# A change to a kernel

A Trainium2 kernel in Tile for eight cores. Each change is traced through the code before it is run; then its result is given, and at the end why.

## The inputs

From the reference program:

~~~python
kernel_name = 'mk_flamingo_gated_d1_seqx_r4_59f8c8'
~~~

The reference program's inputs, by name, type and shape, before any split over the cores:

~~~text
x: bfloat16 [16, 112, 512]
ctx_1024: bfloat16 [16, 375, 256]
g_xattn: bfloat16 [1]
g_ffn: bfloat16 [1]
L0_xattn_Wq: bfloat16 [512, 512]
L0_xattn_bq: bfloat16 [512]
L0_xattn_Wk: bfloat16 [256, 512]
L0_xattn_bk: bfloat16 [512]
L0_xattn_Wv: bfloat16 [256, 512]
L0_xattn_bv: bfloat16 [512]
L0_xattn_Wkv_dca: bfloat16 [256, 1024]
L0_xattn_bkv_dca: bfloat16 [1024]
L0_xattn_qn_w: bfloat16 [32]
L0_xattn_qn_b: bfloat16 [32]
L0_xattn_kn_w: bfloat16 [32]
L0_xattn_kn_b: bfloat16 [32]
L0_xattn_kn_dca_w: bfloat16 [32]
L0_xattn_kn_dca_b: bfloat16 [32]
L0_xattn_Wo: bfloat16 [512, 512]
L0_xattn_bo: bfloat16 [512]
L0_ffn_Wg: bfloat16 [2, 512]
L0_ffn_W0a: bfloat16 [1024, 512]
L0_ffn_b0a: bfloat16 [1024]
L0_ffn_W0b: bfloat16 [512, 1024]
L0_ffn_b0b: bfloat16 [512]
L0_ffn_W1a: bfloat16 [1024, 512]
L0_ffn_b1a: bfloat16 [1024]
L0_ffn_W1b: bfloat16 [512, 1024]
L0_ffn_b1b: bfloat16 [512]
~~~

## The kernel

This version passes the check below. Parts that the changes do not touch are left out, as marked.

~~~python
import numpy as np
import ml_dtypes
from concourse import mybir
import concourse.bass as bass
BF = mybir.dt.bfloat16
F32 = mybir.dt.float32
I32 = mybir.dt.int32
ACT = mybir.ActivationFunctionType
ALU = mybir.AluOpType
AX = mybir.AxisListType
ENG = mybir.EngineType
ALL = ("core_a", "core_b", "hbm")
SCALE = 32 ** -0.5
NM, ND, NK = 359, 16, 375
SAFE = 69.0
def input_shard_spec():
    return {
        "x": (ALL, None, None),
        "ctx_1024": (ALL, None, None),
        "L0_ffn_W0a": (ALL, None),
        "L0_ffn_W1a": (ALL, None),
        "L0_ffn_W0b": (None, ALL),
        "L0_ffn_W1b": (None, ALL),
    }
def constants():
    p = np.arange(128)
    ident = np.eye(128)
    jm = (p[:, None] // 32 == p[None, :] // 32) / 32.0
    cm = ident - jm
    jc = np.zeros((128, 4, 128))
# ... lines 31 to 40 left out
    cs = np.concatenate([sa.reshape(128, 512), sb.reshape(128, 512)], 1)
    return [a.astype(ml_dtypes.bfloat16) for a in (ca, jc.reshape(128, 512), cs)]
def kernel(tc, ins, outs):
    nc = tc.nc
    out = outs[0]
    V, S, G, T = nc.vector, nc.scalar, nc.gpsimd, nc.tensor
# ... lines 47 to 49 left out
    cb_d = nc.inline_tensor(cb_np, name="cb_d")
# ... lines 51 to 55 left out
    ):
        def sm(dt=F32):
            return smp.tile([128, 512 if dt == F32 else 1024], dt, name="smt", tag="sm")
        S.preload_act_table_set("natural_log_exp_and_others")
        xs = wp.tile([112, 2, 512], BF, name="xs")
        cs = wp.tile([128, 2, 3, 256], BF, name="cs")
        x, ctx = ins["x"], ins["ctx_1024"]
        ca = wp.tile([128, 256], BF, name="ca")
        wq = wp.tile([128, 4, 512], BF, name="wq")
        wkv = wp.tile([128, 2, 16, 2, 32], BF, name="wkv")
        wkvf = wkv[:].rearrange("p k h t d -> p k (h t d)")
        wd = wp.tile([128, 2, 1024], BF, name="wd")
        wo = wp.tile([128, 4, 512], BF, name="wo")
        cbt = wp.tile([128, 512], BF, name="cbt")
        sab = wp.tile([128, 2, 4, 128], BF, name="sab")
        fa = wp.tile([128, 2, 512], BF, name="fa")
        fb = wp.tile([128, 2, 4, 128], BF, name="fb")
        bb = wp.tile([112, 3, 512], BF, name="bb")
        wg = wp.tile([112, 2, 512], BF, name="wg")
        R0 = wp.tile([128, 128], BF, name="R0")
        R1 = wp.tile([128, 128], BF, name="R1")
        R2 = wp.tile([128, 128], BF, name="R2")
        R = wp.tile([128, 128], BF, name="R")
        warm = wp.tile([128, 512], BF, name="warm")
# ... lines 80 to 84 left out
        def keep_busy(n):
            for _ in range(n):
                for i in range(2):
                    T.matmul(sm()[:], warm[:, 0:128], warm[:], start=True, stop=True)
        kn = lambda a: a.rearrange("(k p) n -> p k n", p=128)
        rows = lambda nm: ins[nm].rearrange("(a p) -> a p", p=128)
        def kvbias(q, dst, r0, nm, t):
            v = ins[nm].rearrange("(a g t d) -> a g t d", a=2, g=4, t=2)
            q.dma_start(out=dst[r0:r0 + 2, :].rearrange("a (g d) -> a g d", g=4), in_=v[:, :, t, :])
        last = {}
        gb = wp.tile([112, 2], BF, name="gb")
        nc.sync.dma_start(out=xs[:], in_=x.rearrange("b s d -> s b d"))
        nc.scalar.dma_start(out=ca[:], in_=ca_d[:, :])
        kvbias(nc.scalar, R0, 0, "L0_xattn_bk", 0)
        kvbias(nc.scalar, R0, 2, "L0_xattn_bv", 0)
        nc.gpsimd.dma_start(out=R1[0:4, :], in_=rows("L0_xattn_bq"))
        nc.gpsimd.dma_start(out=R1[4:12, :], in_=rows("L0_xattn_bkv_dca"))
        for i, nm in enumerate(("L0_xattn_qn_b", "L0_xattn_qn_w", "L0_xattn_kn_w", "L0_xattn_kn_dca_w")):
            nc.gpsimd.dma_start(out=R2[i:i + 1, :].rearrange("a (g d) -> a g d", g=4),
                                in_=ins[nm][:].unsqueeze(0).unsqueeze(0).to_broadcast([1, 4, 32]))
        nc.sync.dma_start(out=cs[:, 0, 0:2, :], in_=ctx[0, 0:256].rearrange("(j p) d -> p j d", p=128))
        nc.sync.dma_start(out=cs[:119, :, 2, :], in_=ctx[:, 256:375].rearrange("b p d -> p b d"))
        nc.sync.dma_start(out=wkvf[:, :, 0:512], in_=kn(ins["L0_xattn_Wk"]))
        nc.sync.dma_start(out=wkvf[:, :, 512:1024], in_=kn(ins["L0_xattn_Wv"]))
        for i in range(2):
            nc.sync.dma_start(out=wq[:, :, 256 * i:256 * i + 256], in_=kn(ins["L0_xattn_Wq"])[:, :, 256 * i:256 * i + 256])
        nc.sync.dma_start(out=wd[:, :, 0:512], in_=kn(ins["L0_xattn_Wkv_dca"])[:, :, 0:512])
        nc.sync.dma_start(out=cbt[:], in_=cb_d[:, :])
        nc.sync.dma_start(out=gb[:, 0:1], in_=ins["g_xattn"][:].unsqueeze(0).to_broadcast([112, 1]))
        nc.sync.dma_start(out=gb[:, 1:2], in_=ins["g_ffn"][:].unsqueeze(0).to_broadcast([112, 1]))
        nc.sync.dma_start(out=cs[:, 1, 0:2, :], in_=ctx[1, 0:256].rearrange("(j p) d -> p j d", p=128))
        kvbias(nc.gpsimd, R, 16, "L0_xattn_bk", 1)
        kvbias(nc.gpsimd, R, 18, "L0_xattn_bv", 1)
        nc.gpsimd.dma_start(out=R[0:8, :], in_=rows("L0_ffn_b0a"))
        last["pool"] = nc.gpsimd.dma_start(out=R[8:16, :], in_=rows("L0_ffn_b1a"))
        nc.sync.dma_start(out=sab[:].rearrange("p a c n -> p (a c n)"), in_=sab_d[:, :])
        for e in (1, 0):
            nc.sync.dma_start(out=fa[:, e, :], in_=ins["L0_ffn_W%da" % e][:, :])
            nc.sync.dma_start(out=fb[:, e], in_=kn(ins["L0_ffn_W%db" % e]))
        nc.sync.dma_start(out=wd[:, :, 512:1024], in_=kn(ins["L0_xattn_Wkv_dca"])[:, :, 512:1024])
        nc.sync.dma_start(out=wg[:], in_=ins["L0_ffn_Wg"][:, :].unsqueeze(0).to_broadcast([112, 2, 512]))
        nc.sync.dma_start(out=wo[:], in_=kn(ins["L0_xattn_Wo"]))
        for i, nm in enumerate(("L0_xattn_bo", "L0_ffn_b0b", "L0_ffn_b1b")):
            nc.sync.dma_start(out=bb[:, i, :], in_=ins[nm][:].unsqueeze(0).to_broadcast([112, 512]))
        ident, cm = ca[:, 0:128], ca[:, 128:256]
        jc = cbt[:].rearrange("p (c h) -> p c h", c=4)
        mb = wp.tile([128, 4, 128], BF, name="mb")
        G.tensor_copy(mb[:].rearrange("p c (g d) -> p (c g) d", g=4), ident[:, 0:16].unsqueeze(2).to_broadcast([128, 16, 32]))
        eps = wp.tile([128, 2], F32, name="eps")
        V.memset(eps[:, 0:1], 1e-5)
        V.memset(eps[:, 1:2], 1e-6)
        nT = wp.tile([128, 2, 112], BF, name="nT")
        V.memset(nT[:], 0.0)
        mk = wp.tile([128, 2], F32, name="mk")
        va = wp.tile([128, 2, 2, 16, 66], BF, name="va")
        vb = wp.tile([128, 2, 16, 66], BF, name="vb")
# ... lines 141 to 146 left out
        for b in range(2):
            G.memset(va[:, b, :, :, 32:33], 1.0)
            G.memset(va[:, b, 0, :, 33:66], 0.0)
            G.tensor_copy(vb[:119, b, :, 32:33], mk[:119, 0:1].unsqueeze(2).to_broadcast([119, 16, 1]))
            G.tensor_copy(vb[:119, b, :, 65:66], mk[:119, 1:2].unsqueeze(2).to_broadcast([119, 16, 1]))
        half = wp.tile([112, 1], F32, name="half")
        G.memset(half[:], -0.5)
        pe = [wp.tile([128, 3, 4, 4, 128], BF, name="pe%d" % b) for b in range(2)]
        for b in range(2):
            G.memset(pe[b][:, :, :, :, 112:128], 0.0)
        tg = wp.tile([112, 2], F32, name="tg")
        dwg = wp.tile([112, 512], F32, name="dwg")
        def stats(src):
            st = tp.tile([112, 6], F32, name="st")
            V.bn_stats(st[:], src)
            mv = tp.tile([112, 2], F32, name="mv")
            V.bn_aggr(mv[:], st[:])
            return mv
        def normalise(src, mv, rs):
            xn = tp.tile([112, 512], BF, name="xn")
            V.tensor_scalar(out=xn[:], in0=src, scalar1=mv[:, 0:1], scalar2=rs, op0=ALU.subtract, op1=ALU.mult)
            return xn
        def transpose4(xn, p):
            pv = p[:, 0:448].rearrange("p (k q) -> p k q", k=4)
            for k in range(4):
                T.transpose(pv[:, k, :], xn[:, k * 128:(k + 1) * 128], ident[:112, :112])
            return pv
        xT = wp.tile([128, 4, 2, 112], BF, name="xT")
        cT = wp.tile([128, 2, 2, NK], BF, name="cT")
        def ctx_t(b, js):
            ps = [sm(BF) for d in range(2)]
            lo, hi = js[0] * 128, min(js[-1] * 128 + 128, NK)
            for j in js:
                n = 128 if j < 2 else 119
                for d in range(2):
                    T.transpose(ps[d][:, j * 128:j * 128 + n], cs[:n, b, j, d * 128:(d + 1) * 128], ident[:n, :n])
            def evac(copy):
                for d in range(2):
                    copy(cT[:, d, b, lo:hi], ps[d][:, lo:hi])
            return evac
        wk = wp.tile([128, 2, 512], BF, name="wk")
        wkm = wp.tile([128, 2, 16], F32, name="wkm")
        def sum_w(i):
            hs = slice(8 * i, 8 * i + 8)
            V.tensor_reduce(out=wkm[:, :, hs], in_=wkv[:, :, hs, 0, :], axis=AX.X, op=ALU.add)
        def centre_w(i):
            hs = slice(8 * i, 8 * i + 8)
            for k in range(2):
                V.scalar_tensor_tensor(out=wk[:, k, 256 * i:256 * i + 256].rearrange("p (h d) -> p h d", h=8),
                                       in0=wkm[:, k, hs].unsqueeze(2).to_broadcast([128, 8, 32]), scalar=-1.0 / 32,
                                       in1=wkv[:, k, hs, 0, :], op0=ALU.mult, op1=ALU.add)
        cb = wp.tile([128, 4], F32, name="cb")
        colk = wp.tile([128, 4], BF, name="colk")
        colb = wp.tile([128, 2, 24], BF, name="colb")
        bvs = wp.tile([128, 4], F32, name="bvs")
        wcol = wp.tile([128, 4], F32, name="wcol")
        flag = wp.tile([1, 1], I32, name="flag")
        fbias = wp.tile([128, 16], F32, name="fbias")
        def k_columns():
            pt = sm(BF)
            T.transpose(pt[:, 0:128], R0[:], ident)
            V.tensor_copy(colk[:], pt[:, 0:4])
        def k_bias():
            pt = sm()
            T.matmul(pt[:, 0:4], cm, colk[:], start=True, stop=True)
            V.tensor_copy(cb[:], pt[:, 0:4])
        def weight_columns():
            pt = sm(BF)
            T.transpose(pt[:, 0:128], R2[:], ident)
            yield
            V.tensor_copy(colb[:, 1, :], pt[:, 0:24])
            V.tensor_scalar(out=wcol[:, 0:2], in0=colb[:, 1, 0:2], scalar1=SCALE, scalar2=None, op0=ALU.mult)
            V.tensor_copy(wcol[:, 2:4], colb[:, 1, 2:4])
            V.tensor_mul(pr[:], colb[:, 1, 2:4].unsqueeze(1).to_broadcast([128, 2, 2]),
                         colb[:, 1, 0:2].unsqueeze(2).to_broadcast([128, 2, 2]))
            yield
        pr = wp.tile([128, 2, 2], BF, name="pr")
        bs = wp.tile([1, 6], F32, name="bs")
        def bound():
# ... lines 226 to 238 left out
            yield
            V.tensor_mul(flag[:], bs[:, 4:5], bs[:, 5:6])
            yield
        kka = [wp.tile([128, 4, 128], BF, name="kka%d" % b) for b in range(2)]
        kkb = [wp.tile([128, 4, NK - 128], BF, name="kkb%d" % b) for b in range(2)]
        qT = [wp.tile([128, 4, 112], BF, name="qT%d" % b) for b in range(2)]
        qraw = wp.tile([128, 4, 256], BF, name="qraw")
        qc = wp.tile([128, 4, 256], BF, name="qc")
        qsq = wp.tile([128, 4, 256], BF, name="qsq")
        qh = wp.tile([128, 2, 4, 112], BF, name="qh")
        rq = wp.tile([128, 256], BF, name="rq")
        kc = wp.tile([128, 2, 4, NM], BF, name="kc")
        ksq = wp.tile([128, 2, 4, NM], BF, name="ksq")
        rk = wp.tile([128, 2, NM], BF, name="rk")
        def rstd(dst, sq, n):
            pv = sm()
            for c in range(4):
                T.matmul(pv[:, 0:n], jc[:, c, :], sq[:, c, :], start=c == 0, stop=c == 3)
            yield
            lt = tp.tile([128, NM], F32, name="lt")
            S.activation(lt[:, 0:n], pv[:, 0:n], ACT.Ln, bias=eps[:, 1:2])
            S.activation(dst, lt[:, 0:n], ACT.Exp, scale=-0.5)
            yield
        def q_raw(h):
            p = sm().rearrange("p (k q) -> p k q", k=2)
            for i in range(2):
                c = 2 * h + i
                for d in range(4):
                    T.matmul(p[:, i, 0:224], wq[:, d, c * 128:(c + 1) * 128], xT[:, d].rearrange("p b q -> p (b q)"),
                             start=i == 0 and d == 0, stop=False)
                T.matmul(p[:, i, 0:224], R1[:], ident[:, c:c + 1].to_broadcast([128, 224]), start=False, stop=False)
            yield
            for i in range(2):
                c = 2 * h + i
                T.matmul(p[:, i, 224:256], R1[:], ident[:, 4 + c:5 + c].to_broadcast([128, 32]), start=False, stop=False)
                for d in range(2):
                    T.matmul(p[:, i, 224:256].rearrange("p (b q) -> p b q", b=2), wd[:, d, c * 128:(c + 1) * 128],
                             cT[:, d, :, NM:NK], start=False, stop=i == 1 and d == 1)
            yield
            (S.copy if h else V.tensor_copy)(qraw[:, 2 * h:2 * h + 2, :], p)
            yield
        def q_centre(h):
            p = sm()
            T.matmul(p[:], cm, qraw[:, 2 * h:2 * h + 2, :].rearrange("p a b -> p (a b)"), start=True, stop=True)
            flat = lambda t: t[:, 2 * h:2 * h + 2, :].rearrange("p a b -> p (a b)")
            if h:
                S.activation(flat(qsq), p[:], ACT.Square)
                return lambda: V.tensor_copy(flat(qc), p[:])
            S.copy(flat(qc), p[:])
            V.tensor_mul(flat(qsq), flat(qc), flat(qc))
        def q_scale(b):
            p = sm()[:, 0:448].rearrange("p (k q) -> p k q", k=4)
            for c in range(4):
                T.matmul(p[:, c, :], mb[:, c, :], rq[:, 112 * b:112 * b + 112], start=c == 0, stop=c == 3)
            def scale():
                V.scalar_tensor_tensor(out=qh[:, b], in0=qc[:, :, 112 * b:112 * b + 112], scalar=wcol[:, 1:2],
                                       in1=p, op0=ALU.mult, op1=ALU.mult)
                (G if b else V).tensor_scalar(out=qT[b][:], in0=qh[:, b], scalar1=wcol[:, 0:1], scalar2=None, op0=ALU.add)
            return scale
        def dca_scale():
            p = sm()[:, 0:128].rearrange("p (k q) -> p k q", k=4)
            for c in range(4):
                T.matmul(p[:, c, :], mb[:, c, :], rq[:, 224:256], start=c == 0, stop=c == 3)
            def scale():
                for b in range(2):
                    V.scalar_tensor_tensor(out=kkb[b][:, :, NM - 128:NK - 128], in0=qc[:, :, 224 + 16 * b:240 + 16 * b],
                                           scalar=wcol[:, 3:4], in1=p[:, :, 16 * b:16 * b + 16], op0=ALU.mult, op1=ALU.mult)
            return scale
        def k_raw(b, c, p, on_act):
            for d in range(2):
                T.matmul(p[:, 0:NM], wk[:, d, c * 128:(c + 1) * 128], cT[:, d, b, 0:NM], start=d == 0, stop=d == 1)
            yield
            if on_act:
                S.activation(kc[:, b, c, :], p[:, 0:NM], ACT.Identity, bias=cb[:, c:c + 1])
            else:
                V.tensor_scalar(out=kc[:, b, c, :], in0=p[:, 0:NM], scalar1=cb[:, c:c + 1], scalar2=None, op0=ALU.add)
            yield
        def k_sq(b, h, eng):
            eng.tensor_tensor(out=ksq[:, b, 2 * h:2 * h + 2], in0=kc[:, b, 2 * h:2 * h + 2, :],
                              in1=kc[:, b, 2 * h:2 * h + 2, :], op=ALU.mult)
        def k_scale_a(b):
            p = sm()[:, 0:512].rearrange("p (k q) -> p k q", k=4)
            for c in range(4):
                T.matmul(p[:, c, :], mb[:, c, :], rk[:, b, 0:128], start=c == 0, stop=c == 3)
            def scale():
                V.scalar_tensor_tensor(out=kka[b][:], in0=kc[:, b, :, 0:128], scalar=wcol[:, 2:3], in1=p, op0=ALU.mult, op1=ALU.mult)
            return scale
        def k_scale_b(b, h):
            p = sm()[:, 0:462].rearrange("p (k q) -> p k q", k=2)
            for i in range(2):
                T.matmul(p[:, i, :], mb[:, 2 * h + i, :], rk[:, b, 128:NM], start=i == 0, stop=i == 1)
            def scale():
                V.scalar_tensor_tensor(out=kkb[b][:, 2 * h:2 * h + 2, 0:NM - 128], in0=kc[:, b, 2 * h:2 * h + 2, 128:NM],
                                       scalar=wcol[:, 2:3], in1=p, op0=ALU.mult, op1=ALU.mult)
            return scale
        def v_proj(b, j, on_act=False, now=True):
            p = sm()
            pr_ = p.rearrange("p (h d) -> p h d", h=16)
            n = 128 if j < 2 else 119
            for d in range(2):
                T.matmul(p[:n, :], cT[:, d, b, min(j, 2) * 128:min(j, 2) * 128 + n],
                         wkv[:, d, :, 1, :] if j < 3 else wd[:, d, 512:1024], start=d == 0, stop=d == 1)
            def evac():
                if j < 2:
                    (S.copy if on_act else V.tensor_copy)(va[:, b, j, :, 0:32], pr_)
                    return
                dst, m = vb[:119, b, :, 33 * j - 66:33 * j - 34], mk[:119, j - 2:j - 1]
                if on_act:
                    S.activation(dst, pr_[:119], ACT.Copy, scale=m)
                else:
                    V.tensor_scalar(out=dst, in0=pr_[:119], scalar1=m, scalar2=None, op0=ALU.mult)
            if now:
                evac()
            return evac
        wsh = [wp.tile([128, 2, 4, 128], BF, name="wsh%d" % e) for e in range(2)]
        wall = [wp.tile([128, 8, 2, 4, 128], BF, name="wall%d" % e) for e in range(2)]
        def ffn_shard(e, copy):
            p = sm(BF).rearrange("p (a k q) -> p a k q", a=2, k=4)
            for k in range(4):
                T.transpose(p[:, 0, k, :], fa[:, e, k * 128:(k + 1) * 128], ident)
                T.transpose(p[:, 1, k, :], fb[:, e, k, :], ident)
            yield
            copy(wsh[e][:], p)
            yield
        def gather():
            with tc.collective(replica_groups=groups, shared_outs=[wall[1][:], wall[0][:]], sems=2) as cc:
                incs = {}
                for e in (1, 0):
                    incs[e] = cc.remote_dma_broadcast_einops(
                        wall[e][:].rearrange("p r a k q -> p r (a k q)"), wsh[e][:].rearrange("p a k q -> p (a k q)"),
                        remote_sem=cc.sems[e], repeat="R p f -> S p R f")
                    yield
                for e in (1, 0):
                    cc.wait_inc(cc.sems[e], incs[e], acquire=[wall[e][:]])
            yield
        def gates():
            V.tensor_scalar(out=tg[:], in0=gb[:], scalar1=20.0, scalar2=None, op0=ALU.min)
            S.activation(tg[:], tg[:], ACT.Exp, scale=2.0)
            yield
            V.tensor_scalar(out=tg[:], in0=tg[:], scalar1=1.0, scalar2=None, op0=ALU.add)
            V.reciprocal(tg[:], tg[:])
            V.tensor_scalar(out=tg[:], in0=tg[:], scalar1=-2.0, scalar2=1.0, op0=ALU.mult, op1=ALU.add)
            yield
# ... lines 382 to 389 left out
        xo = wp.tile([112, 2, 512], F32, name="xo")
        bo2 = wp.tile([112, 512], F32, name="bo2")
        def pool_rows():
            G.tensor_tensor(out=dwg[:], in0=wg[:, 0, :], in1=wg[:, 1, :], op=ALU.subtract)
            G.tensor_scalar(out=bo2[:], in0=bb[:, 0, :], scalar1=tg[:, 0:1], scalar2=None, op0=ALU.mult)
            for b in range(2):
                G.tensor_tensor(out=xo[:, b, :], in0=xs[:, b, :], in1=bo2[:], op=ALU.add)
        bd = wp.tile([128, 4, 4, 16], BF, name="bd")
        def row_max(b, scales=()):
            with tc.If(safe == 0):
                for scale in scales:
                    scale()
                V.memset(bd[:], 0.0)
                for g in range(4):
                    p = slice(32 * g, 32 * g + 32)
                    V.tensor_copy(bd[p, :, g, :], kkb[b][p, :, NM - 128:NK - 128])
                nm = tp.tile([112, 4, 32], BF, name="nm")
                pm2 = [sm(), sm()]
                for h in range(16):
                    c, s = h // 4, h % 4
                    p = pm2[h % 2]
                    ps = slice(32 * s, 32 * s + 32)
                    T.matmul(p[:112, 0:128], qT[b][ps, c, :], kka[b][ps, c, :], start=True, stop=False)
                    T.matmul(p[:112, 128:NM], qT[b][ps, c, :], kkb[b][ps, c, 0:NM - 128], start=False, stop=True)
                    V.tensor_reduce(out=nm[:, 0, h:h + 1], in_=p[:112, 0:NM], axis=AX.X, op=ALU.max, negate=True)
                p = pm2[0]
                for c in range(4):
                    T.matmul(p[:112, c * 64:(c + 1) * 64], qT[b][:, c, :], bd[:, c].rearrange("p g n -> p (g n)"), start=c == 0, stop=c == 3)
                V.tensor_reduce(out=nm[:, 0, 16:32], in_=p[:112, 0:256].rearrange("p (h n) -> p h n", h=16), axis=AX.X, op=ALU.max, negate=True)
                V.tensor_copy(nm[:, 1:4, :], nm[:, 0:1, :].to_broadcast([112, 3, 32]))
                T.matmul(pm2[1][:, 0:112], nm[:].rearrange("p a b -> p (a b)"), ident[:112, :112], start=True, stop=True)
                V.tensor_copy(nT[:, b, :], pm2[1][:, 0:112])
        def scores(b, j):
            n = 128 if j < 2 else 119
            pp = [sm() for _ in range(4)]
            for c in range(4):
                for s in range(4):
                    ps = slice(32 * s, 32 * s + 32)
                    T.matmul(pp[s][:n, c * 112:(c + 1) * 112], (kka[b][ps, c, :] if j == 0 else kkb[b][ps, c, j * 128 - 128:j * 128 - 128 + n]), qT[b][ps, c, :], start=c == 0, stop=False)
                for s in range(4):
                    ps = slice(32 * s, 32 * s + 32)
                    T.matmul(pp[s][:n, c * 112:(c + 1) * 112], sab[ps, 0 if j < 2 else 1, c, 0:n], nT[ps, b, :], start=False, stop=c == 3)
            for s in range(4):
                S.activation(pe[b][:n, j, s, :, 0:112], pp[s][:n, 0:448].rearrange("p (c q) -> p c q", c=4), ACT.Exp)
        x2 = wp.tile([112, 2, 512], F32, name="x2")
        cts = [wp.tile([112, 2, 16, 32], BF, name="ct%d" % b) for b in range(2)]
        rcs = [wp.tile([112, 4, 4, 2, 1], F32, name="rc%d" % b) for b in range(2)]
        cxT = [wp.tile([128, 4, 112], BF, name="cxT%d" % b) for b in range(2)]
        def attend(b, hh):
            pa = sm()
            av = pa[:, 0:264].rearrange("p (h d) -> p h d", h=4)
            for h4 in range(4):
                for j in range(2):
                    n = 66 if j == 0 else 33
                    T.matmul(av[:, h4, 0:n], pe[b][:, j, h4, hh, :], va[:, b, j, 4 * hh + h4, 0:n], start=h4 == 0 and j == 0, stop=False)
            yield
            for h4 in range(4):
                T.matmul(av[:, h4, :], pe[b][:119, 2, h4, hh, :], vb[:119, b, 4 * hh + h4, :], start=False, stop=h4 == 3)
            a2 = av[:112].rearrange("p h (t d) -> p h t d", t=2)
            V.reciprocal(rcs[b][:, hh], a2[:, :, :, 32:33])
            yield
            V.tensor_mul(cts[b][:, :, 4 * hh:4 * hh + 4, :].rearrange("p t h d -> p h t d"), a2[:, :, :, 0:32],
                         rcs[b][:, hh].to_broadcast([112, 4, 2, 32]))
            yield
# ... lines 454 to 465 left out
        al = wp.tile([112, 2, 2], F32, name="al")
        x2T = wp.tile([128, 2, 4, 112], BF, name="x2T")
        norm2 = {}
        def prep(b):
            mv = stats(x2[:, b, :])
            rs = tp.tile([112, 2], F32, name="rs2")
            if b == 0:
                S.activation(rs[:, 0:1], mv[:, 1:2], ACT.Ln, bias=eps[:112, 0:1])
                S.activation(rs[:, 1:2], rs[:, 0:1], ACT.Exp, scale=-0.5)
            else:
                V.tensor_scalar(out=rs[:, 0:1], in0=mv[:, 1:2], scalar1=1e-5, scalar2=None, op0=ALU.add)
                G.tensor_tensor(out=rs[:, 1:2], in0=rs[:, 0:1], in1=half[:], op=ALU.pow)
            yield
            norm2[b] = normalise(x2[:, b, :], mv, rs[:, 1:2])
            yield
            gt = tp.tile([112, 512], BF, name="gt")
            gs = tp.tile([112, 1], F32, name="gs")
# ... lines 483 to 485 left out
            yield
        def prep_t(b, copy):
            copy(x2T[:, b], transpose4(norm2[b], sm(BF)))
        hid = [wp.tile([128, 2, 8, 112], BF, name="hid%d" % b) for b in range(2)]
        def layer1(b, e, rh, eng):
            p = sm()
            for r in range(4):
# ... lines 493 to 501 left out
        base = [wp.tile([112, 512], F32, name="base%d" % b) for b in range(2)]
# ... lines 503 to 507 left out
        every = [wp.tile([112, 8, 256], BF, name="every%d" % i) for i in range(4)]
        t2 = [wp.tile([112, 512], F32, name="t%d" % b) for b in range(2)]
        ys = [wp.tile([112, 256], BF, name="y%d" % i) for i in range(4)]
        def layer2(b, e, dst, base, lo, hi):
            p = sm()
            n = hi - lo
# ... lines 514 to 517 left out
        def send(pieces):
            with tc.collective(replica_groups=groups, shared_outs=[every[i][:] for i, *_ in pieces], sems=len(pieces)) as cc:
                incs = []
                for n, (i, b, lo, hi, make) in enumerate(pieces):
                    make()
                    incs.append(cc.remote_dma_broadcast_einops(every[i][:], ys[i][:], remote_sem=cc.sems[n], repeat="R p f -> S p R f"))
                for n, (i, b, lo, hi, make) in enumerate(pieces):
                    cc.wait_inc(cc.sems[n], incs[n], acquire=[every[i][:]])
                    nc.sync.dma_start(out=ov[:, b, :, lo:hi], in_=every[i][:])
        with tc.manual_schedule(engines={ENG.PE, ENG.Activation, ENG.DVE, ENG.Pool}):
            keep_busy(4)
            mvs = [stats(xs[:, b, :]) for b in range(2)]
            rss = [tp.tile([112, 1], F32, name="rs") for b in range(2)]
            for b in range(2):
                S.activation(rss[b][:], mvs[b][:, 1:2], ACT.Ln, bias=eps[:112, 0:1])
            for b in range(2):
                S.activation(rss[b][:], rss[b][:], ACT.Exp, scale=-0.5)
            ctx_t(0, (0, 1, 2))(S.copy)
            keep_busy(1)
            xn = [normalise(xs[:, b, :], mvs[b], rss[b][:]) for b in range(2)]
            sum_w(0)
            for b in range(2):
                S.copy(xT[:, :, b, :], transpose4(xn[b], sm(BF)))
            k_columns()
            c1z = ctx_t(1, (2,))
            v0 = [v_proj(0, j, True, False) for j in range(2)]
            centre_w(0)
            k_bias()
            sum_w(1)
            centre_w(1)
            def k0(c, b=0, act=True):
                g = k_raw(b, c, sm(), act)
                next(g)
                return g
            kg = [k0(0), k0(1)]
            c1z(S.copy)
            next(kg[0])
            next(kg[1])
            v0[0]()
            qg = [q_raw(0), q_raw(1)]
            next(qg[0])
            kg = [k0(2), k0(3)]
            next(kg[0])
            next(kg[1])
            k_sq(0, 0, V)
            gg = gates()
            next(gg)
            v0[1]()
            next(qg[0])
            next(qg[0])
            next(qg[1])
            next(qg[1])
            wcg = weight_columns()
            next(wcg)
            next(qg[1])
            k_sq(0, 1, V)
            next(wcg)
            next(gg)
            q_centre(0)
            qc1 = q_centre(1)
            bnd = bound()
            next(bnd)
            rg = rstd(rk[:, 0, :], ksq[:, 0], NM)
            next(rg)
            next(rg)
            for _ in range(5):
                next(bnd)
            qc1()
            rq_ = rstd(rq[:], qsq[:], 256)
            next(rq_)
            next(rq_)
            c1 = ctx_t(1, (0, 1))
            ka0 = k_scale_a(0)
            f1 = ffn_shard(1, S.copy)
            next(f1)
            qs0 = q_scale(0)
            c1(S.copy)
            next(f1)
            ga = gather()
            next(ga)
            kg = [k0(c, 1) for c in range(2)]
            safe = nc.values_load(flag[0:1, 0:1], engines=[ENG.PE, ENG.DVE], min_val=0, max_val=1)
            ka0()
            qs0()
            for g in kg:
                next(g)
            k_sq(1, 0, G)
            scales = [k_scale_b(0, 0), k_scale_b(0, 1), dca_scale()]
            row_max(0, scales)
            for _ in range(6):
                sm()
            scores(0, 0)
            for scale in scales:
                scale()
            kg = [k0(c, 1, False) for c in range(2, 4)]
            for g in kg:
                next(g)
            scores(0, 1)
            k_sq(1, 1, V)
            q_scale(1)()
            v_proj(0, 2)
            rg = rstd(rk[:, 1, :], ksq[:, 1], NM)
            next(rg)
            next(rg)
            v_proj(0, 3)
            scores(0, 2)
            k_scale_a(1)()
            scales = [k_scale_b(1, 0), k_scale_b(1, 1)]
            row_max(1, scales)
            scores(1, 0)
            for scale in scales:
                scale()
            f0 = ffn_shard(0, V.tensor_copy)
            pool_rows()
            av = {(b, hh): attend(b, hh) for b in range(2) for hh in range(4)}
            both = lambda b, hh: [next(av[b, hh]) for _ in range(3)]
            both(0, 0)
            both(0, 1)
# ... lines 636 to 682 left out
            def last_layer(b, i, e):
                c = slice(256 * i, 256 * i + 256)
                dst, src = (t2[b][:, c], base[b][:, c]) if e == 1 else (ys[2 * b + i][:], t2[b][:, c])
                layer2(b, e, dst, src, c.start, c.stop)
# ... lines 687 to 693 left out
            def tail(i):
                last_layer(1, i, 1)
                last_layer(1, i, 0)
            send([(2 + i, 1, 256 * i, 256 * i + 256, lambda i=i: tail(i)) for i in range(2)])
~~~

## The check

Each version is built for the chip and then run in the instruction-level simulator with its race detector on. The run must end, and the outputs must be finite and agree with the reference within bounds. A version can fail by a data race, a semaphore race, a deadlock, NaN or inf, wrong values, a read of memory that it has not written, or a refusal by the build. The simulator fills memory that was never written with NaN and refuses most reads of bytes that still belong to an earlier tile. Tile gives a tile its slot at its first write; tiles of one tag take their slots in the order in which the code first writes them, while other ready work may be reordered; a deadlock over slots is found when the kernel is built.

## Change 1, to the kernel above

~~~diff
--- before.py
+++ after.py
@@ -93,26 +93,28 @@
             q.dma_start(out=dst[r0:r0 + 2, :].rearrange("a (g d) -> a g d", g=4), in_=v[:, :, t, :])
         last = {}
         gb = wp.tile([112, 2], BF, name="gb")
-        nc.sync.dma_start(out=xs[:], in_=x.rearrange("b s d -> s b d"))
+        xr = x.rearrange("b s d -> s b d")
+        nc.sync.dma_start(out=xs[:, 0, :], in_=xr[:, 0, :])
         nc.scalar.dma_start(out=ca[:], in_=ca_d[:, :])
-        kvbias(nc.scalar, R0, 0, "L0_xattn_bk", 0)
-        kvbias(nc.scalar, R0, 2, "L0_xattn_bv", 0)
+        nc.sync.dma_start(out=cs[:, 0, 0:2, :], in_=ctx[0, 0:256].rearrange("(j p) d -> p j d", p=128))
+        nc.scalar.dma_start(out=wkvf[:, :, 0:512], in_=kn(ins["L0_xattn_Wk"]))
+        kvbias(nc.gpsimd, R0, 0, "L0_xattn_bk", 0)
+        kvbias(nc.gpsimd, R0, 2, "L0_xattn_bv", 0)
         nc.gpsimd.dma_start(out=R1[0:4, :], in_=rows("L0_xattn_bq"))
         nc.gpsimd.dma_start(out=R1[4:12, :], in_=rows("L0_xattn_bkv_dca"))
         for i, nm in enumerate(("L0_xattn_qn_b", "L0_xattn_qn_w", "L0_xattn_kn_w", "L0_xattn_kn_dca_w")):
             nc.gpsimd.dma_start(out=R2[i:i + 1, :].rearrange("a (g d) -> a g d", g=4),
                                 in_=ins[nm][:].unsqueeze(0).unsqueeze(0).to_broadcast([1, 4, 32]))
-        nc.sync.dma_start(out=cs[:, 0, 0:2, :], in_=ctx[0, 0:256].rearrange("(j p) d -> p j d", p=128))
-        nc.sync.dma_start(out=cs[:119, :, 2, :], in_=ctx[:, 256:375].rearrange("b p d -> p b d"))
-        nc.sync.dma_start(out=wkvf[:, :, 0:512], in_=kn(ins["L0_xattn_Wk"]))
         nc.sync.dma_start(out=wkvf[:, :, 512:1024], in_=kn(ins["L0_xattn_Wv"]))
         for i in range(2):
             nc.sync.dma_start(out=wq[:, :, 256 * i:256 * i + 256], in_=kn(ins["L0_xattn_Wq"])[:, :, 256 * i:256 * i + 256])
+        nc.sync.dma_start(out=cs[:119, :, 2, :], in_=ctx[:, 256:375].rearrange("b p d -> p b d"))
+        nc.sync.dma_start(out=cbt[:], in_=cb_d[:, :])
+        nc.sync.dma_start(out=xs[:, 1, :], in_=xr[:, 1, :])
         nc.sync.dma_start(out=wd[:, :, 0:512], in_=kn(ins["L0_xattn_Wkv_dca"])[:, :, 0:512])
-        nc.sync.dma_start(out=cbt[:], in_=cb_d[:, :])
+        nc.sync.dma_start(out=cs[:, 1, 0:2, :], in_=ctx[1, 0:256].rearrange("(j p) d -> p j d", p=128))
         nc.sync.dma_start(out=gb[:, 0:1], in_=ins["g_xattn"][:].unsqueeze(0).to_broadcast([112, 1]))
         nc.sync.dma_start(out=gb[:, 1:2], in_=ins["g_ffn"][:].unsqueeze(0).to_broadcast([112, 1]))
-        nc.sync.dma_start(out=cs[:, 1, 0:2, :], in_=ctx[1, 0:256].rearrange("(j p) d -> p j d", p=128))
         kvbias(nc.gpsimd, R, 16, "L0_xattn_bk", 1)
         kvbias(nc.gpsimd, R, 18, "L0_xattn_bv", 1)
         nc.gpsimd.dma_start(out=R[0:8, :], in_=rows("L0_ffn_b0a"))
@@ -129,7 +131,6 @@
         ident, cm = ca[:, 0:128], ca[:, 128:256]
         jc = cbt[:].rearrange("p (c h) -> p c h", c=4)
         mb = wp.tile([128, 4, 128], BF, name="mb")
-        G.tensor_copy(mb[:].rearrange("p c (g d) -> p (c g) d", g=4), ident[:, 0:16].unsqueeze(2).to_broadcast([128, 16, 32]))
         eps = wp.tile([128, 2], F32, name="eps")
         V.memset(eps[:, 0:1], 1e-5)
         V.memset(eps[:, 1:2], 1e-6)
@@ -173,17 +174,18 @@
             return pv
         xT = wp.tile([128, 4, 2, 112], BF, name="xT")
         cT = wp.tile([128, 2, 2, NK], BF, name="cT")
-        def ctx_t(b, js):
-            ps = [sm(BF) for d in range(2)]
-            lo, hi = js[0] * 128, min(js[-1] * 128 + 128, NK)
-            for j in js:
-                n = 128 if j < 2 else 119
+        def ctx_t(b):
+            p = sm(BF)[:, 0:512].rearrange("p (d n) -> p d n", d=2)
+            for j in range(2):
                 for d in range(2):
-                    T.transpose(ps[d][:, j * 128:j * 128 + n], cs[:n, b, j, d * 128:(d + 1) * 128], ident[:n, :n])
-            def evac(copy):
+                    T.transpose(p[:, d, 128 * j:128 * j + 128], cs[:, b, j, d * 128:(d + 1) * 128], ident)
+            return lambda: S.copy(cT[:, :, b, 0:256], p)
+        def ctx_tz():
+            p = sm(BF).rearrange("p (d b n) -> p d b n", d=2, b=2)[:, :, :, 0:119]
+            for b in range(2):
                 for d in range(2):
-                    copy(cT[:, d, b, lo:hi], ps[d][:, lo:hi])
-            return evac
+                    T.transpose(p[:, d, b, 0:119], cs[:119, b, 2, d * 128:(d + 1) * 128], ident[:119, :119])
+            return lambda: S.copy(cT[:, :, :, 256:375], p)
         wk = wp.tile([128, 2, 512], BF, name="wk")
         wkm = wp.tile([128, 2, 16], F32, name="wkm")
         def sum_w(i):
@@ -242,11 +244,12 @@
         kka = [wp.tile([128, 4, 128], BF, name="kka%d" % b) for b in range(2)]
         kkb = [wp.tile([128, 4, NK - 128], BF, name="kkb%d" % b) for b in range(2)]
         qT = [wp.tile([128, 4, 112], BF, name="qT%d" % b) for b in range(2)]
-        qraw = wp.tile([128, 4, 256], BF, name="qraw")
-        qc = wp.tile([128, 4, 256], BF, name="qc")
-        qsq = wp.tile([128, 4, 256], BF, name="qsq")
+        NQ = (112, 144)
+        qraw = [wp.tile([128, 4, n], BF, name="qraw%d" % n) for n in NQ]
+        qc = [wp.tile([128, 4, n], BF, name="qc%d" % n) for n in NQ]
+        qsq = [wp.tile([128, 4, n], BF, name="qsq%d" % n) for n in NQ]
+        rq = [wp.tile([128, n], BF, name="rq%d" % n) for n in NQ]
         qh = wp.tile([128, 2, 4, 112], BF, name="qh")
-        rq = wp.tile([128, 256], BF, name="rq")
         kc = wp.tile([128, 2, 4, NM], BF, name="kc")
         ksq = wp.tile([128, 2, 4, NM], BF, name="ksq")
         rk = wp.tile([128, 2, NM], BF, name="rk")
@@ -259,63 +262,71 @@
             S.activation(lt[:, 0:n], pv[:, 0:n], ACT.Ln, bias=eps[:, 1:2])
             S.activation(dst, lt[:, 0:n], ACT.Exp, scale=-0.5)
             yield
-        def q_raw(h):
+        def dca_raw(o, c, start, stop):
+            T.matmul(o, R1[:], ident[:, 4 + c:5 + c].to_broadcast([128, 32]), start=start, stop=False)
+            for d in range(2):
+                T.matmul(o.rearrange("p (b q) -> p b q", b=2), wd[:, d, c * 128:(c + 1) * 128],
+                         cT[:, d, :, NM:NK], start=False, stop=stop and d == 1)
+        def q_raw(g, h, copy):
             p = sm().rearrange("p (k q) -> p k q", k=2)
             for i in range(2):
                 c = 2 * h + i
                 for d in range(4):
-                    T.matmul(p[:, i, 0:224], wq[:, d, c * 128:(c + 1) * 128], xT[:, d].rearrange("p b q -> p (b q)"),
+                    T.matmul(p[:, i, 0:112], wq[:, d, c * 128:(c + 1) * 128], xT[:, d, g, :],
                              start=i == 0 and d == 0, stop=False)
-                T.matmul(p[:, i, 0:224], R1[:], ident[:, c:c + 1].to_broadcast([128, 224]), start=False, stop=False)
-            yield
-            for i in range(2):
-                c = 2 * h + i
-                T.matmul(p[:, i, 224:256], R1[:], ident[:, 4 + c:5 + c].to_broadcast([128, 32]), start=False, stop=False)
-                for d in range(2):
-                    T.matmul(p[:, i, 224:256].rearrange("p (b q) -> p b q", b=2), wd[:, d, c * 128:(c + 1) * 128],
-                             cT[:, d, :, NM:NK], start=False, stop=i == 1 and d == 1)
-            yield
-            (S.copy if h else V.tensor_copy)(qraw[:, 2 * h:2 * h + 2, :], p)
-            yield
-        def q_centre(h):
-            p = sm()
-            T.matmul(p[:], cm, qraw[:, 2 * h:2 * h + 2, :].rearrange("p a b -> p (a b)"), start=True, stop=True)
-            flat = lambda t: t[:, 2 * h:2 * h + 2, :].rearrange("p a b -> p (a b)")
-            if h:
-                S.activation(flat(qsq), p[:], ACT.Square)
-                return lambda: V.tensor_copy(flat(qc), p[:])
-            S.copy(flat(qc), p[:])
-            V.tensor_mul(flat(qsq), flat(qc), flat(qc))
+                T.matmul(p[:, i, 0:112], R1[:], ident[:, c:c + 1].to_broadcast([128, 112]), start=False, stop=g == 0 and i == 1)
+            yield
+            if g:
+                for i in range(2):
+                    dca_raw(p[:, i, 112:144], 2 * h + i, False, i == 1)
+            copy(qraw[g][:, 2 * h:2 * h + 2, :], p[:, :, 0:NQ[g]])
+            yield
+        def q_centre(g, h, copy):
+            p = sm()[:, 0:2 * NQ[g]]
+            flat = lambda t: t[g][:, 2 * h:2 * h + 2, :].rearrange("p a b -> p (a b)")
+            T.matmul(p, cm, flat(qraw), start=True, stop=True)
+            S.activation(flat(qsq), p, ACT.Square)
+            copy(flat(qc), p)
         def q_scale(b):
             p = sm()[:, 0:448].rearrange("p (k q) -> p k q", k=4)
             for c in range(4):
-                T.matmul(p[:, c, :], mb[:, c, :], rq[:, 112 * b:112 * b + 112], start=c == 0, stop=c == 3)
+                T.matmul(p[:, c, :], mb[:, c, :], rq[b][:, 0:112], start=c == 0, stop=c == 3)
             def scale():
-                V.scalar_tensor_tensor(out=qh[:, b], in0=qc[:, :, 112 * b:112 * b + 112], scalar=wcol[:, 1:2],
+                V.scalar_tensor_tensor(out=qh[:, b], in0=qc[b][:, :, 0:112], scalar=wcol[:, 1:2],
                                        in1=p, op0=ALU.mult, op1=ALU.mult)
                 (G if b else V).tensor_scalar(out=qT[b][:], in0=qh[:, b], scalar1=wcol[:, 0:1], scalar2=None, op0=ALU.add)
             return scale
-        def dca_scale():
+        def dca_keys(src, r):
             p = sm()[:, 0:128].rearrange("p (k q) -> p k q", k=4)
             for c in range(4):
-                T.matmul(p[:, c, :], mb[:, c, :], rq[:, 224:256], start=c == 0, stop=c == 3)
-            def scale():
-                for b in range(2):
-                    V.scalar_tensor_tensor(out=kkb[b][:, :, NM - 128:NK - 128], in0=qc[:, :, 224 + 16 * b:240 + 16 * b],
+                T.matmul(p[:, c, :], mb[:, c, :], r, start=c == 0, stop=c == 3)
+            def scale(bs=(0, 1)):
+                for b in bs:
+                    V.scalar_tensor_tensor(out=kkb[b][:, :, NM - 128:NK - 128], in0=src[:, :, 16 * b:16 * b + 16],
                                            scalar=wcol[:, 3:4], in1=p[:, :, 16 * b:16 * b + 16], op0=ALU.mult, op1=ALU.mult)
             return scale
-        def k_raw(b, c, p, on_act):
-            for d in range(2):
-                T.matmul(p[:, 0:NM], wk[:, d, c * 128:(c + 1) * 128], cT[:, d, b, 0:NM], start=d == 0, stop=d == 1)
-            yield
-            if on_act:
-                S.activation(kc[:, b, c, :], p[:, 0:NM], ACT.Identity, bias=cb[:, c:c + 1])
-            else:
-                V.tensor_scalar(out=kc[:, b, c, :], in0=p[:, 0:NM], scalar1=cb[:, c:c + 1], scalar2=None, op0=ALU.add)
-            yield
-        def k_sq(b, h, eng):
-            eng.tensor_tensor(out=ksq[:, b, 2 * h:2 * h + 2], in0=kc[:, b, 2 * h:2 * h + 2, :],
-                              in1=kc[:, b, 2 * h:2 * h + 2, :], op=ALU.mult)
+        def k_raw(b, part, cs, on_act, dst=None):
+            lo, hi = ((0, 128), (128, NM))[part]
+            n, nc_ = hi - lo, len(cs)
+            dst = kc[:, b, cs[0]:cs[-1] + 1, lo:hi] if dst is None else dst
+            p = sm()[:, 0:nc_ * n].rearrange("p (k q) -> p k q", k=nc_)
+            for i, c in enumerate(cs):
+                for d in range(2):
+                    T.matmul(p[:, i, :], wk[:, d, c * 128:(c + 1) * 128], cT[:, d, b, lo:hi], start=i == 0 and d == 0, stop=i == nc_ - 1 and d == 1)
+            def evac():
+                if on_act:
+                    for i, c in enumerate(cs):
+                        S.activation(dst[:, i, :], p[:, i, :], ACT.Identity, bias=cb[:, c:c + 1])
+                else:
+                    V.tensor_tensor(out=dst, in0=p, in1=cb[:, cs[0]:cs[-1] + 1].unsqueeze(2).to_broadcast([128, nc_, n]), op=ALU.add)
+            return evac
+        def k_sq(b, part, cs, eng):
+            lo, hi = ((0, 128), (128, NM))[part]
+            v = lambda t: t[:, b, cs[0]:cs[-1] + 1, lo:hi]
+            eng.tensor_tensor(out=v(ksq), in0=v(kc), in1=v(kc), op=ALU.mult)
+        def k_rstd(b, part):
+            lo, hi = ((0, 128), (128, NM))[part]
+            return rstd(rk[:, b, lo:hi], ksq[:, b, :, lo:hi], hi - lo)
         def k_scale_a(b):
             p = sm()[:, 0:512].rearrange("p (k q) -> p k q", k=4)
             for c in range(4):
@@ -323,12 +334,14 @@
             def scale():
                 V.scalar_tensor_tensor(out=kka[b][:], in0=kc[:, b, :, 0:128], scalar=wcol[:, 2:3], in1=p, op0=ALU.mult, op1=ALU.mult)
             return scale
-        def k_scale_b(b, h):
+        def k_scale_b(b, h, src=None, r=None):
+            src = kc[:, b, :, 128:NM] if src is None else src
+            r = rk[:, b, 128:NM] if r is None else r
             p = sm()[:, 0:462].rearrange("p (k q) -> p k q", k=2)
             for i in range(2):
-                T.matmul(p[:, i, :], mb[:, 2 * h + i, :], rk[:, b, 128:NM], start=i == 0, stop=i == 1)
+                T.matmul(p[:, i, :], mb[:, 2 * h + i, :], r, start=i == 0, stop=i == 1)
             def scale():
-                V.scalar_tensor_tensor(out=kkb[b][:, 2 * h:2 * h + 2, 0:NM - 128], in0=kc[:, b, 2 * h:2 * h + 2, 128:NM],
+                V.scalar_tensor_tensor(out=kkb[b][:, 2 * h:2 * h + 2, 0:NM - 128], in0=src[:, 2 * h:2 * h + 2, :],
                                        scalar=wcol[:, 2:3], in1=p, op0=ALU.mult, op1=ALU.mult)
             return scale
         def v_proj(b, j, on_act=False, now=True):
@@ -395,8 +408,39 @@
             for b in range(2):
                 G.tensor_tensor(out=xo[:, b, :], in0=xs[:, b, :], in1=bo2[:], op=ALU.add)
         bd = wp.tile([128, 4, 4, 16], BF, name="bd")
+        uc = wp.tile([128, 4, NM - 128], BF, name="uc")
+        us = wp.tile([128, 4, NM - 128], BF, name="us")
+        ur = wp.tile([128, NM - 128], F32, name="ur")
+        uh = wp.tile([128, NM - 128], F32, name="uh")
+        ub = wp.tile([128, NM - 128], BF, name="ub")
+        def early_keys():
+            def norm(n):
+                V.tensor_mul(us[:, :, 0:n], uc[:, :, 0:n], uc[:, :, 0:n])
+                p = sm()
+                for c in range(4):
+                    T.matmul(p[:, 0:n], jc[:, c, :], us[:, c, 0:n], start=c == 0, stop=c == 3)
+                V.tensor_scalar(out=ur[:, 0:n], in0=p[:, 0:n], scalar1=1e-6, scalar2=None, op0=ALU.add)
+                V.memset(uh[:], -0.5)
+                G.tensor_tensor(out=ub[:, 0:n], in0=ur[:, 0:n], in1=uh[:, 0:n], op=ALU.pow)
+            for cs in ((0, 1), (2, 3)):
+                k_raw(0, 1, cs, False, uc[:, cs[0]:cs[1] + 1, :])()
+            norm(NM - 128)
+            for h in range(2):
+                k_scale_b(0, h, uc, ub[:])()
+            p = sm()[:, 0:128].rearrange("p (k q) -> p k q", k=4)
+            for c in range(4):
+                dca_raw(p[:, c, :], c, c == 0, c == 3)
+            V.tensor_copy(us[:, :, 0:32], p)
+            p = sm()[:, 0:128].rearrange("p (k q) -> p k q", k=4)
+            for c in range(4):
+                T.matmul(p[:, c, :], cm, us[:, c, 0:32], start=c == 0, stop=c == 3)
+            V.tensor_copy(uc[:, :, 0:32], p)
+            norm(32)
+            dca_keys(uc[:, :, 0:32], ub[:, 0:32])((0,))
         def row_max(b, scales=()):
             with tc.If(safe == 0):
+                if b == 0:
+                    early_keys()
                 for scale in scales:
                     scale()
                 V.memset(bd[:], 0.0)
@@ -526,107 +570,122 @@
                     nc.sync.dma_start(out=ov[:, b, :, lo:hi], in_=every[i][:])
         with tc.manual_schedule(engines={ENG.PE, ENG.Activation, ENG.DVE, ENG.Pool}):
             keep_busy(4)
-            mvs = [stats(xs[:, b, :]) for b in range(2)]
-            rss = [tp.tile([112, 1], F32, name="rs") for b in range(2)]
-            for b in range(2):
-                S.activation(rss[b][:], mvs[b][:, 1:2], ACT.Ln, bias=eps[:112, 0:1])
-            for b in range(2):
-                S.activation(rss[b][:], rss[b][:], ACT.Exp, scale=-0.5)
-            ctx_t(0, (0, 1, 2))(S.copy)
+            def x_norm(b):
+                mv = stats(xs[:, b, :])
+                rs = tp.tile([112, 1], F32, name="rs")
+                S.activation(rs[:], mv[:, 1:2], ACT.Ln, bias=eps[:112, 0:1])
+                S.activation(rs[:], rs[:], ACT.Exp, scale=-0.5)
+                yield
+                xn = normalise(xs[:, b, :], mv, rs[:])
+                yield
+                S.copy(xT[:, :, b, :], transpose4(xn, sm(BF)))
+                yield
+            xg = [x_norm(b) for b in range(2)]
+            next(xg[0])
+            V.tensor_copy(mb[:].rearrange("p c (g d) -> p (c g) d", g=4), ident[:, 0:16].unsqueeze(2).to_broadcast([128, 16, 32]))
+            next(xg[0])
+            ctx_t(0)()
             keep_busy(1)
-            xn = [normalise(xs[:, b, :], mvs[b], rss[b][:]) for b in range(2)]
+            next(xg[0])
             sum_w(0)
-            for b in range(2):
-                S.copy(xT[:, :, b, :], transpose4(xn[b], sm(BF)))
             k_columns()
-            c1z = ctx_t(1, (2,))
-            v0 = [v_proj(0, j, True, False) for j in range(2)]
             centre_w(0)
             k_bias()
+            ka = [k_raw(0, 0, (0, 1), True)]
+            v0 = v_proj(0, 0, True, False)
+            ka[0]()
             sum_w(1)
+            q0 = [q_raw(0, 0, S.copy), q_raw(0, 1, V.tensor_copy)]
+            next(q0[0])
             centre_w(1)
-            def k0(c, b=0, act=True):
-                g = k_raw(b, c, sm(), act)
-                next(g)
-                return g
-            kg = [k0(0), k0(1)]
-            c1z(S.copy)
-            next(kg[0])
-            next(kg[1])
-            v0[0]()
-            qg = [q_raw(0), q_raw(1)]
-            next(qg[0])
-            kg = [k0(2), k0(3)]
-            next(kg[0])
-            next(kg[1])
-            k_sq(0, 0, V)
-            gg = gates()
-            next(gg)
-            v0[1]()
-            next(qg[0])
-            next(qg[0])
-            next(qg[1])
-            next(qg[1])
+            v0()
+            ka.append(k_raw(0, 0, (2, 3), True))
+            next(q0[1])
+            next(q0[0])
+            ka[1]()
+            q_centre(0, 0, V.tensor_copy)
+            next(q0[1])
+            k_sq(0, 0, (0, 1, 2, 3), V)
+            q_centre(0, 1, V.tensor_copy)
+            cz = ctx_tz()
+            rka = k_rstd(0, 0)
+            next(rka)
+            next(rka)
+            rq0 = rstd(rq[0][:], qsq[0], 112)
+            next(rq0)
+            next(rq0)
             wcg = weight_columns()
             next(wcg)
-            next(qg[1])
-            k_sq(0, 1, V)
             next(wcg)
-            next(gg)
-            q_centre(0)
-            qc1 = q_centre(1)
+            cz()
             bnd = bound()
             next(bnd)
-            rg = rstd(rk[:, 0, :], ksq[:, 0], NM)
-            next(rg)
-            next(rg)
+            ka0 = k_scale_a(0)
+            ka0()
+            qs0 = q_scale(0)
             for _ in range(5):
                 next(bnd)
-            qc1()
-            rq_ = rstd(rq[:], qsq[:], 256)
-            next(rq_)
-            next(rq_)
-            c1 = ctx_t(1, (0, 1))
-            ka0 = k_scale_a(0)
-            f1 = ffn_shard(1, S.copy)
-            next(f1)
-            qs0 = q_scale(0)
-            c1(S.copy)
-            next(f1)
-            ga = gather()
-            next(ga)
-            kg = [k0(c, 1) for c in range(2)]
-            safe = nc.values_load(flag[0:1, 0:1], engines=[ENG.PE, ENG.DVE], min_val=0, max_val=1)
-            ka0()
             qs0()
-            for g in kg:
-                next(g)
-            k_sq(1, 0, G)
-            scales = [k_scale_b(0, 0), k_scale_b(0, 1), dca_scale()]
-            row_max(0, scales)
-            for _ in range(6):
-                sm()
+            kb = [k_raw(0, 1, (0, 1), True), k_raw(0, 1, (2, 3), False)]
+            kb[0]()
+            safe = nc.values_load(flag[0:1, 0:1], engines=[ENG.PE, ENG.DVE, ENG.Pool], min_val=0, max_val=1)
+            row_max(0)
             scores(0, 0)
+            kb[1]()
+            k_sq(0, 1, (0, 1, 2, 3), V)
+            rkb = k_rstd(0, 1)
+            next(rkb)
+            next(rkb)
+            next(xg[1])
+            next(xg[1])
+            next(xg[1])
+            scales = [k_scale_b(0, h) for h in range(2)]
             for scale in scales:
                 scale()
-            kg = [k0(c, 1, False) for c in range(2, 4)]
-            for g in kg:
+            q1 = [q_raw(1, 0, V.tensor_copy), q_raw(1, 1, V.tensor_copy)]
+            for g in q1:
+                next(g)
                 next(g)
             scores(0, 1)
-            k_sq(1, 1, V)
+            q_centre(1, 0, V.tensor_copy)
+            q_centre(1, 1, V.tensor_copy)
+            rq1 = rstd(rq[1][:], qsq[1], 144)
+            next(rq1)
+            next(rq1)
+            ctx_t(1)()
+            dk = dca_keys(qc[1][:, :, 112:144], rq[1][:, 112:144])
+            dk()
+            k_raw(1, 0, (0, 1, 2, 3), False)()
+            k_sq(1, 0, (0, 1, 2, 3), V)
+            rk1 = k_rstd(1, 0)
+            next(rk1)
             q_scale(1)()
-            v_proj(0, 2)
-            rg = rstd(rk[:, 1, :], ksq[:, 1], NM)
-            next(rg)
-            next(rg)
-            v_proj(0, 3)
             scores(0, 2)
+            next(rk1)
             k_scale_a(1)()
+            kb = [k_raw(1, 1, (0, 1), True), k_raw(1, 1, (2, 3), False)]
+            kb[0]()
+            kb[1]()
+            k_sq(1, 1, (0, 1, 2, 3), V)
+            rk1 = k_rstd(1, 1)
+            next(rk1)
+            next(rk1)
             scales = [k_scale_b(1, 0), k_scale_b(1, 1)]
             row_max(1, scales)
             scores(1, 0)
             for scale in scales:
                 scale()
+            f1 = ffn_shard(1, V.tensor_copy)
+            next(f1)
+            next(f1)
+            ga = gather()
+            next(ga)
+            gg = gates()
+            next(gg)
+            next(gg)
+            v_proj(0, 1)
+            v_proj(0, 2)
+            v_proj(0, 3)
             f0 = ffn_shard(0, V.tensor_copy)
             pool_rows()
             av = {(b, hh): attend(b, hh) for b in range(2) for hh in range(4)}
~~~

### Trace

1. The hunks in order.
 - DMA: `xs` is split by batch. `Wk` goes to the scalar queue, the `R0` rows go to gpsimd, and the `cs`, `cbt` and `wd` loads are reordered.
 - The `mb` fill leaves Pool.
 - `ctx_t` becomes one bank per batch, and `ctx_tz` is new (one bank, `[128,2,2,119]`).
 - `qraw/qc/qsq/rq` become two tiles each, widths 112 and 144.
 - `dca_raw`, `q_raw`, `q_centre`, `dca_keys`, `k_raw`, `k_sq` and `k_rstd` are new or rewritten. `k_scale_b` gains `src` and `r`.
 - `uc, us, ur, uh, ub` and `early_keys` are new, and `early_keys` runs inside `tc.If(safe == 0)`.
 - The schedule is rewritten: `safe` is also loaded on Pool, and `gates`, `f1`, `gather` and the `v_proj` calls move later.

2. DMA coverage.
 - `xs[:, 0, :]` and `xs[:, 1, :]` together cover the old `xs[:]`.
 - `cs[:, 0, 0:2]`, `cs[:119, :, 2]` and `cs[:, 1, 0:2]` are all still loaded.
 - `wkvf` 0:512 and 512:1024, both `wq` halves, `wd` 0:512 and `cbt` all remain.
 - `R0` rows 0:4 are still written, now from gpsimd. Its earlier fill is in left-out lines. Both accesses name the same tile, so Tile orders them whatever the queue. Coverage is complete.

3. `mb`. Does anything read it before the new writer? `V.tensor_copy(mb[:]...)` stands after the first `next(xg[0])`. The first reader is `k_scale_a(0)`, much later. Its source `ident` is `ca`, which is loaded. Closed.

4. `ctx_t` and `ctx_tz`.
 - `ctx_t`: `p` is `[128,2,256]` bf16, and j=0,1 fill 0:128 and 128:256 for each d. The copy target `cT[:, :, b, 0:256]` has the same order (d, n).
 - `ctx_tz`: the bank is 2·2·256 bf16 = 1024 elements = 2 KiB. Each transpose writes 119 columns at offset 256·(2d+b).
 - The Trainium skill's PSUM page says a 2-byte transpose writes pairs and an odd count zeroes the following half-word. Here that is column 119 of the same 256 block. The next block starts at 256 and the copy reads 0:119, so no live data is hit.
 - The target `cT[:, :, :, 256:375]` is (d, b, n), which matches. Columns 0:375 are all written for both batches.

5. `q_raw` accumulation.
 - For g=0, `start` is true only at i=0, d=0. That clears the bank, and i=1 then overwrites where bits are clear. The stop comes at `g == 0 and i == 1`.
 - For g=1, the main part covers columns 0:112 and `dca_raw` covers 112:144 of each 256 block. Its first matmul (`R1` with `ident[:, 4+c]`) meets clear bits and two `wd` matmuls add. The stop comes at i=1, d=1.
 - The copy takes 0:NQ[g], so every column it reads was written. `dca_raw` reads `cT[:, d, :, 359:375]`, written by `cz()` well before.

6. `q_centre`.
 - The operand `flat(qraw)` is `qraw[g][:, 2h:2h+2, :]`, 224 or 288 columns. ACT squares and DVE copies the same bank. That would be a collision if unordered, but both read one tile and Tile's bank tracker serializes them.
 - For g=0, h=0 `next(q0[0])` has been called twice, and `q0[1]` twice before h=1.
 - `rstd(rq[0][:], qsq[0], 112)` then reads four written chunks.

7. `k_raw`.
 - Part 0 with two chunks uses 256 columns, part 1 with two uses 462, and `k_raw(1, 0, (0,1,2,3))` uses 512. All fit one bank.
 - In the DVE form, `V.tensor_tensor(out=dst, in0=p, in1=cb[...]...)` has one PSUM input only. `cb` is fp32 SBUF, written by `k_bias()` before `ka[0]()`.
 - `wk` 0:256 comes from `centre_w(0)`. `centre_w(1)` precedes `ka.append(k_raw(0, 0, (2, 3), True))`.
 - The argument `cs` hides the tile `cs` only inside these functions, and none of them needs the tile.

8. Batch 0 keys.
 - `kc[:,0,0:4,0:128]` is complete after `ka[1]()`, then come `k_sq`, `k_rstd(0, 0)` and `ka0()`. `wcol` is written by the second `next(wcg)`, ahead of `ka0()` and `qs0()`.
 - `scores(0, 0)` reads only `kka[0]`, `qT[0]`, `sab` and `nT`, and `nT` was set to zero by memset.
 - `scores(0, 1)` reads `kkb[0]` 0:128, after both `k_scale_b` calls. `scores(0, 2)` reads 128:247, whose last 16 columns come from `dk()`, emitted before it.

9. `early_keys`. `row_max(0)` now runs before the normal `kkb[0]` exists. Does it read unwritten keys?
 - `k_raw(0, 1, cs, False, uc[...])` fills `uc` chunks 0:2 and 2:4, 231 columns each.
 - `norm(231)` squares into `us`, sums through `jc`, adds 1e-6, and Pool raises to -0.5 into `ub`. `G.tensor_tensor` touches only SBUF (`ur`, `uh`, `ub`), which respects Pool's lack of PSUM access.
 - `k_scale_b(0, h, uc, ub[:])` writes `kkb[0]` 0:231 for h=0,1. The dca part writes `us` 0:32, centres through `cm` into `uc` 0:32, renormalises, and `dca_keys(...)((0,))` writes 231:247.
 - All 247 columns are therefore written before `bd` and the 16-head loop. The later normal writes replace them, ordered by Tile's WAR and WAW tracking.

10. Engines in the If. `early_keys` uses PE, DVE and Pool, and `engines=[ENG.PE, ENG.DVE, ENG.Pool]` matches. No ACT instruction is inside: `on_act` is False and `rstd` is not called. `flag` is written at the end of `bound()`. The count of `next(bnd)` is 1 + 5, as before, so its unseen yields are consumed equally.

11. Slots of tag `sm`. The size of `smp` is left out; PSUM gives 8 banks at most.
 - Around `row_max(0)` one tile, `kb[1]`, stays unevacuated. Inside, each tile of `early_keys` is consumed before the next pair, then `pm2` takes two.
 - `scores(0, 0)` takes four beside `kb[1]`: five live. The `kb[1]()` evacuation on DVE waits for PE matmuls already issued.
 - Earlier, `cz`, `rka`, `rq0` and `wcg` are at most four live. `row_max(1, scales)` holds two scale tiles plus `pm2`.
 - The old code held three scale tiles across the If of `row_max(0, scales)`. The removed `sm()` loop never wrote its tiles, so it owned no slots.

12. Batch 1.
 - `next(xg[1])` three times writes `xT[:, :, 1]` before `q1`. `ctx_t(1)()` precedes `k_raw(1, 0, ...)`.
 - `dk()` writes the dca columns of both batches.
 - `row_max(1, scales)` gets the scales inside the block, and `kka[1]`, `qT[1]` precede it.
 - `k_rstd(1, 1)` follows `k_sq(1, 1, ...)`, which follows both `kb` evacuations.

13. Moved ends.
 - `gates` finishes both yields before `pool_rows()` reads `tg`. `f1` writes `wsh[1]` before `next(ga)` broadcasts it, and `f0` still follows.
 - `v_proj(0, 0..3)` all precede `attend`. Batch 1's `v_proj` calls are in left-out lines.
 - SBUF growth is about 6 KiB: two tiles of 1848 B, two of 924 B, one of 462 B. The total cannot be formed because some pools are left out.

14. Weighing. No step ended in a failure. The riskiest new access is `row_max(0)` reading `kkb[0]` before the normal scaling. It is closed by `early_keys()`, which fills 0:231 through `k_scale_b(0, h, uc, ub[:])()` and 231:247 through `dca_keys(...)((0,))`. Residual doubt lies in unseen pool sizes and the Pool work inside the If. The forecast is a pass.

Verdict before the run: it passes the check (chance of passing: 77 in 100).

### Result

The version was refused by the build.

~~~text
ValueError: Not enough space for pool "t" with 7.625 kb per partition, max_allocated=0 in MemoryType.SB. There was 3.46875 kb per partition left
Pool allocated at kernel.py:62
~~~

## Why change 1 failed

Another version passed the same check. Against the failing version:

~~~diff
--- before.py
+++ after.py
@@ -150,7 +150,7 @@
             G.memset(va[:, b, 0, :, 33:66], 0.0)
             G.tensor_copy(vb[:119, b, :, 32:33], mk[:119, 0:1].unsqueeze(2).to_broadcast([119, 16, 1]))
             G.tensor_copy(vb[:119, b, :, 65:66], mk[:119, 1:2].unsqueeze(2).to_broadcast([119, 16, 1]))
-        half = wp.tile([112, 1], F32, name="half")
+        half = wp.tile([128, 1], F32, name="half")
         G.memset(half[:], -0.5)
         pe = [wp.tile([128, 3, 4, 4, 128], BF, name="pe%d" % b) for b in range(2)]
         for b in range(2):
@@ -408,10 +408,8 @@
             for b in range(2):
                 G.tensor_tensor(out=xo[:, b, :], in0=xs[:, b, :], in1=bo2[:], op=ALU.add)
         bd = wp.tile([128, 4, 4, 16], BF, name="bd")
-        uc = wp.tile([128, 4, NM - 128], BF, name="uc")
-        us = wp.tile([128, 4, NM - 128], BF, name="us")
+        uc, us = kc[:, 1, :, 128:NM], ksq[:, 1, :, 128:NM]
         ur = wp.tile([128, NM - 128], F32, name="ur")
-        uh = wp.tile([128, NM - 128], F32, name="uh")
         ub = wp.tile([128, NM - 128], BF, name="ub")
         def early_keys():
             def norm(n):
@@ -420,8 +418,7 @@
                 for c in range(4):
                     T.matmul(p[:, 0:n], jc[:, c, :], us[:, c, 0:n], start=c == 0, stop=c == 3)
                 V.tensor_scalar(out=ur[:, 0:n], in0=p[:, 0:n], scalar1=1e-6, scalar2=None, op0=ALU.add)
-                V.memset(uh[:], -0.5)
-                G.tensor_tensor(out=ub[:, 0:n], in0=ur[:, 0:n], in1=uh[:, 0:n], op=ALU.pow)
+                G.tensor_tensor(out=ub[:, 0:n], in0=ur[:, 0:n], in1=half[:].to_broadcast([128, n]), op=ALU.pow)
             for cs in ((0, 1), (2, 3)):
                 k_raw(0, 1, cs, False, uc[:, cs[0]:cs[1] + 1, :])()
             norm(NM - 128)
@@ -518,7 +515,7 @@
                 S.activation(rs[:, 1:2], rs[:, 0:1], ACT.Exp, scale=-0.5)
             else:
                 V.tensor_scalar(out=rs[:, 0:1], in0=mv[:, 1:2], scalar1=1e-5, scalar2=None, op0=ALU.add)
-                G.tensor_tensor(out=rs[:, 1:2], in0=rs[:, 0:1], in1=half[:], op=ALU.pow)
+                G.tensor_tensor(out=rs[:, 1:2], in0=rs[:, 0:1], in1=half[:112, :], op=ALU.pow)
             yield
             norm2[b] = normalise(x2[:, b, :], mv, rs[:, 1:2])
             yield
@@ -626,12 +623,11 @@
             for _ in range(5):
                 next(bnd)
             qs0()
-            kb = [k_raw(0, 1, (0, 1), True), k_raw(0, 1, (2, 3), False)]
-            kb[0]()
+            k_raw(0, 1, (0, 1), True)()
             safe = nc.values_load(flag[0:1, 0:1], engines=[ENG.PE, ENG.DVE, ENG.Pool], min_val=0, max_val=1)
             row_max(0)
             scores(0, 0)
-            kb[1]()
+            k_raw(0, 1, (2, 3), False)()
             k_sq(0, 1, (0, 1, 2, 3), V)
             rkb = k_rstd(0, 1)
             next(rkb)
~~~

The SBUF space of one partition decides the case. The message gives it: pool "t" asks for 7.625 KiB (7808 B) and 3.46875 KiB (3552 B) are left, 4256 B short.

Five new tiles in `wp` take the space: `uc` and `us` 1848 B each, `ur` and `uh` 924 B each, `ub` 462 B, together 6006 B. With the 32-byte padding that the Tile notes suggest, this is 6048 B. The split of `qraw`, `qc`, `qsq` and `rq` costs nothing, since 112 + 144 is again 256 columns. Without the five tiles 9600 B would be left, enough for the 7808 B; so the change overran a slack of about 1792 B.

The repair makes `uc, us = kc[:, 1, :, 128:NM], ksq[:, 1, :, 128:NM]`, views of batch 1 buffers that are written for real only later. It drops `uh` and broadcasts `half`, widened to 128 partitions; the other user takes `half[:112, :]`. That frees 1856 + 1856 + 928 = 4640 B, more than the 4256 B missing, and leaves 384 B spare. Removing `uc` and `us` alone (3712 B) would not have sufficed. This cures the shortage.

On a chip. The build refuses this version, so no program exists and nothing reaches a chip.

The trace in hindsight. Step 13 went wrong: "SBUF growth is about 6 KiB" was counted rightly, then dropped with "The total cannot be formed because some pools are left out." That was assumed, not tried.

The `wp` tiles printed can be added: about 202468 B in the large ones, 704 B in the small ones with their padding, 6006 B new and 102 B of padding on the large and the new ones. Against the 208 KiB (212992 B) that the Trainium skill's SBUF page calls usable, about 3712 B remain before any unseen tile. One buffer each of the printed `tp` tiles (`lt`, `xn`, `gt`, `nm`, `st`, `mv`, `rs`, `rs2`, `gs`) needs 3904 B padded. The pool therefore could not fit even with one buffer per tag; the reported 7808 B is exactly two.

Step 14 named "unseen pool sizes" as residual doubt, though the printed sizes already spoke against a pass. The slots of step 11 with `kb[1]` held across the If stay untested, since the build stopped at the allocation of pool "t".

To carry over. When a change adds scratch tiles of several KiB per partition to a kernel whose weights and gather buffers already fill SBUF, add up the printed tiles in bytes against the usable 208 KiB, and count one buffer per tag for pools whose depth is not printed as a lower bound.
